# A change to a kernel

A Trainium2 kernel in Tile for eight cores. Each change is traced through the code before it is run; then its result is given, and at the end why.

## The inputs

From the reference program:

~~~python
kernel_name = 'mk_hybrid_d1_jaxref_r8_02353d'
~~~

The reference program's inputs, by name, type and shape, before any split over the cores:

~~~text
L0_attn_a_u: bfloat16 [16, 256, 128]
L0_attn_a_A_log: bfloat16 [64]
L0_attn_a_D: bfloat16 [128]
L0_attn_a_C_re: bfloat16 [128, 64]
L0_attn_a_C_im: bfloat16 [128, 64]
L0_attn_a_log_dt: bfloat16 [128]
L0_attn_b_W_attn: bfloat16 [768, 128]
L0_attn_b_W_proj: bfloat16 [128, 512]
L0_ffn_Wg: bfloat16 [128, 8]
L0_ffn_bg: bfloat16 [8]
L0_ffn_W1: bfloat16 [8, 128, 256]
L0_ffn_b1: bfloat16 [8, 256]
L0_ffn_W2: bfloat16 [8, 256, 128]
L0_ffn_b2: bfloat16 [8, 128]
~~~

## The kernel

This version passes the check below. Parts that the changes do not touch are left out, as marked.

~~~python
import math
import ml_dtypes
import numpy as np
import concourse.bass as bass
import concourse.tile as tile
from concourse import mybir
BF = mybir.dt.bfloat16
F32 = mybir.dt.float32
U32 = mybir.dt.uint32
I32 = mybir.dt.int32
DVE_MASKED = ((0, 0),)
PEAK = 38.0
ACT = mybir.ActivationFunctionType
ALU = mybir.AluOpType
AX = mybir.AxisListType
PE = mybir.EngineType.PE
ENG = mybir.EngineType
bf16 = ml_dtypes.bfloat16
def input_shard_spec():
    return {"L0_attn_a_u": (("core_a", "core_b", "hbm"), None, None)}
def _tables():
    k = np.arange(256)[:, None].astype(np.float64)
# ... lines 23 to 30 left out
    fk = np.tile(fk[None], (4, 1, 1)).reshape(128, 8 * 512)
# ... lines 32 to 45 left out
    py = (p[:, None] == p[None, :] - 16) * (1 - low)[None, :]
# ... lines 47 to 49 left out
def kernel(tc: tile.TileContext, ins: dict, outs: list) -> None:
# ... lines 51 to 58 left out
    with tc.sbuf_pool(name="const", bufs=1) as cp, tc.sbuf_pool(name="work", bufs=1) as wp:
        alog = cp.tile([128, 1], BF, name="alog")
        for h, q in enumerate((nc.scalar, nc.gpsimd)):
            q.dma_start(alog[64 * h:64 * h + 64, :], ins["L0_attn_a_A_log"][:].unsqueeze(1))
        ldt = cp.tile([128, 128], BF, name="ldt")
        nc.sync.dma_start(ldt[:], ins["L0_attn_a_log_dt"][:].partition_broadcast(128))
        nc.scalar.preload_act_table_set("natural_log_exp_and_others")
        xx = cp.tile([128, 2, 2, 128], BF, name="xx")
        nc.sync.dma_start(xx[:].rearrange("p b c m -> p b (c m)"), x_in.rearrange("b (p c) m -> p b (c m)", c=2))
        x = [xx[:, b] for b in range(2)]
        cdup = cp.tile([128, 2, 64], BF, name="cdup")
        nc.scalar.dma_start(cdup[:], ins["L0_attn_a_C_re"][:, :].unsqueeze(1).to_broadcast([128, 2, 64]))
        bfc = cp.tile([128, 704], BF, name="bfc")
# ... lines 72 to 78 left out
        cs = cp.tile([128, 2, 2, 256], BF, name="cs")
        nc.scalar.dma_start(cs[:], cs_d[:, :].rearrange("p (l c k) -> p l c k", l=2, c=2))
        fk = cp.tile([128, 4, 8, 128], BF, name="fk")
        fkv = fk_d[:, :].rearrange("p (c b k) -> p c b k", b=8, c=4)
        nc.sync.dma_start(fk[:, 2:4], fkv[:, 2:4])
        f32c = cp.tile([128, 38], F32, name="f32c")
# ... lines 85 to 90 left out
        dbc = cp.tile([128, 128], BF, name="dbc")
        nc.sync.dma_start(dbc[:], ins["L0_attn_a_D"][:].partition_broadcast(128))
        wa = cp.tile([128, 6, 128], BF, name="wa")
        nc.sync.dma_start(wa[:], ins["L0_attn_b_W_attn"].rearrange("(s o) c -> o s c", o=128))
        wpr = cp.tile([128, 4, 128], BF, name="wpr")
        nc.sync.dma_start(wpr[:], ins["L0_attn_b_W_proj"].rearrange("c (s k) -> c s k", s=4))
        wgr = cp.tile([128, 8], BF, name="wgr")
        nc.sync.dma_start(wgr[:], ins["L0_ffn_Wg"][:, :])
        wgb = cp.tile([128, 8], BF, name="wgb")
        nc.sync.dma_start(wgb[:], ins["L0_ffn_Wg"][127, :].partition_broadcast(128))
        wg = cp.tile([128, 2, 8], BF, name="wg")
        nc.gpsimd.memset(wg[:, 1, :], 0.0)
        nc.sync.dma_start(wg[127:128, 0, :], ins["L0_ffn_bg"][:].unsqueeze(0))
        w1r = cp.tile([128, 8, 256], BF, name="w1r")
        nc.sync.dma_start(w1r[0:127], ins["L0_ffn_W1"][:, 0:127, :].rearrange("e d h -> d e h"))
        w1l = cp.tile([128, 8, 256], BF, name="w1l")
        nc.sync.dma_start(w1l[:], ins["L0_ffn_W1"][:, 127, :].partition_broadcast(128))
        w1 = cp.tile([128, 8, 256], BF, name="w1")
        nc.sync.dma_start(w1[127:128], ins["L0_ffn_b1"][:, :].unsqueeze(0))
        w2 = cp.tile([128, 16, 128], BF, name="w2")
        nc.sync.dma_start(w2[:], ins["L0_ffn_W2"].rearrange("e (c p) d -> p (e c) d", p=128))
        b2 = cp.tile([8, 128], BF, name="b2")
        nc.sync.dma_start(b2[:], ins["L0_ffn_b2"][:, :])
        jv = wp.tile([128, 40], F32, name="jv")
        nc.gpsimd.iota(jv[:, 0:32], [[-8, 32]], base=0, channel_multiplier=0, allow_small_or_imprecise_dtypes=True)
        nc.gpsimd.iota(jv[:, 32:40], [[-1, 8]], base=0, channel_multiplier=0, allow_small_or_imprecise_dtypes=True)
        eps = wp.tile([128, 1], F32, name="eps")
        nc.vector.memset(eps[:], 1e-5)
        warm = wp.tile([128, 512], BF, name="warm")
        nc.vector.memset(warm[:], 0.0)
        unit = wp.tile([128, 512], BF, name="unit")
        nc.gpsimd.memset(unit[:], 1.0)
        kd = wp.tile([128, 8, 4, 32], BF, name="kd")
        nc.vector.memset(kd[:, :, :, 16:32], 0.0)
        vmt = [wp.tile([128, 2, 544], BF, name="vm%d" % b) for b in range(2)]
        vzt = [wp.tile([128, 2, 544], BF, name="vz%d" % b) for b in range(2)]
        vm = [t_[:, :, 0:512].rearrange("p t (j x) -> p t j x", j=4) for t_ in vmt]
        vz = [t_[:, :, 0:512].rearrange("p t (j x) -> p t j x", j=4) for t_ in vzt]
        xnc = {n: wp.tile([128, 2, 128], BF, name=n + "xn") for n in ("m1a", "m1b", "m2a", "m2b")}
        def ln_bn(src, pfx):
            st = wp.tile([128, 2, 6], F32, name=pfx + "st")
            for t in range(2):
                nc.vector.bn_stats(st[:, t, :], src[:, t, :])
            return st
        def ln_aggr(st, pfx):
            mv = wp.tile([128, 2, 2], F32, name=pfx + "mv")
            for t in range(2):
                nc.vector.bn_aggr(mv[:, t, :], st[:, t, :])
            return mv
        def ln_stats(src, pfx):
            return ln_aggr(ln_bn(src, pfx), pfx)
        def ln_rstd(mv, pfx):
            rs = wp.tile([128, 2], F32, name=pfx + "rs")
            nc.scalar.activation(rs[:], mv[:, :, 1], ACT.Ln, bias=eps[:])
            nc.scalar.activation(rs[:], rs[:], ACT.Exp, scale=-0.5)
            return rs
        def after(inst, prev):
            tc.add_manual_dep(inst.ins, prev.ins.name, mybir.DependencyInfo(
                mybir.DependencyClass.NoSync, mybir.DependencyReason.DATA), reason="order")
        half = wp.tile([128, 2, 2], F32, name="half")
        nc.vector.memset(half[:, 0], 0.5)
        nc.vector.memset(half[:, 1], -0.5)
        sd, ri = {}, {}
        def center(src, xn, mv):
            for t in range(2):
                r = nc.vector.tensor_scalar(xn[:, t, 0:127], src[:, t, 0:127], mv[:, t, 0:1], None, ALU.subtract)
            return r
        def spread(mv, xn, pfx, bg):
            sd[pfx] = wp.tile([128, 2], F32, name=pfx + "sd")
            ri[pfx] = wp.tile([128, 2], F32, name=pfx + "ri")
            lv = wp.tile([128, 2], F32, name=pfx + "lv")
            col = xn[:, :, 127:128].rearrange("p t o -> p (t o)")
            if bg:
                nc.vector.tensor_scalar(lv[:], mv[:, :, 1], 1e-5, None, ALU.add)
                r = nc.gpsimd.tensor_tensor(col, lv[:], half[:, 0], ALU.pow)
                after(nc.gpsimd.tensor_tensor(ri[pfx][:], lv[:], half[:, 1], ALU.pow), r)
                nc.gpsimd.tensor_tensor(sd[pfx][:], lv[:], ri[pfx][:], ALU.mult)
            else:
# ... lines 169 to 172 left out
        def pool_rstd(mv, pfx):
            rs = wp.tile([128, 2], F32, name=pfx + "rs")
            nc.vector.tensor_scalar(rs[:], mv[:, :, 1], 1e-5, None, ALU.add)
            nc.gpsimd.tensor_tensor(rs[:], rs[:], half[:, 1], ALU.pow)
            return rs
        def ln_apply(eng, src, dst, mv, rs, m=128, prev=None):
            for t in range(2):
                r = eng.tensor_scalar(dst[:, t, 0:m], src[:, t, 0:m], mv[:, t, 0:1], rs[:, t:t + 1],
                                  ALU.subtract, ALU.mult)
                if prev is not None:
                    after(r, prev)
            return r
        def layernorm(src, dst, pfx, m=128):
            mv = ln_stats(src, pfx)
            ln_apply(nc.vector, src, dst, mv, ln_rstd(mv, pfx), m)
        k1 = wp.tile([128, 4, 128], BF, name="k1")
        x1 = [wp.tile([128, 2, 128], F32, name="x1_%d" % b) for b in range(2)]
        xta1 = wp.tile([128, 256], BF, name="m1axt")
        wpz = wp.tile([128, 2, 4, 128], BF, name="wpz")
        wat = wp.tile([128, 6, 128], BF, name="wat")
        wpt = wp.tile([128, 4, 128], BF, name="wpt")
        with tc.psum_pool(name="ps_k", bufs=1) as pk, tc.manual_schedule(engines={PE, ENG.DVE, ENG.Activation, ENG.Pool}):
            kf = pk.tile([128, 4, 128], F32, name="kf")
            def heat(n):
                for i in range(4 * n):
                    nc.tensor.matmul(kf[:, i % 4], lhsT=warm[:, 0:128], rhs=warm[:, 0:128], start=True, stop=True)
            heat(8)
            nega = wp.tile([128, 1], F32, name="nega")
            dtg = wp.tile([128, 16, 4], F32, name="dtg")
# ... lines 202 to 206 left out
            ar1 = wp.tile([128, 64, 32], F32, name="ar1")
            ar2 = wp.tile([128, 64, 8], F32, name="ar2")
            dtf = dtg[:].rearrange("p g m -> p (g m)").unsqueeze(2)
            e1 = wp.tile([128, 16, 128], BF, name="e1")
            e2 = wp.tile([128, 64, 8], BF, name="e2")
            e2c = wp.tile([128, 16, 4, 8], BF, name="e2c")
            u = wp.tile([128, 2, 2, 128], BF, name="u")
            def ar1_part(eng, q):
                s = slice(16 * q, 16 * q + 16)
                eng.tensor_tensor(ar1[:, s, :], dtf[:, s].to_broadcast([128, 16, 32]),
                                  jv[:, 0:32].unsqueeze(1).to_broadcast([128, 16, 32]), ALU.mult)
            def e1_part(q):
                nc.scalar.activation(e1[:].rearrange("p g x -> p (g x)")[:, 512 * q:512 * q + 512],
                                     ar1[:, 16 * q:16 * q + 16, :].rearrange("p s a -> p (s a)"), ACT.Exp, scale=nega[:])
# ... lines 221 to 231 left out
            ct0 = pk.tile([128, 128], BF, name="tpw")
            nc.tensor.transpose(ct0[:], cdup[:].rearrange("p h n -> p (h n)"), ident)
            heat(8)
            cts = wp.tile([128, 16, 4], BF, name="cts")
# ... lines 236 to 246 left out
            ub = wp.tile([128, 2, 4, 128], BF, name="ub")
            def fwd(b):
                up = pk.tile([128, 4, 128], F32, name="up%d" % b)
                for c in range(4):
                    for lc in range(2):
                        nc.tensor.matmul(up[:, c], lhsT=cs[:, lc, c // 2, (c % 2)::2],
                                         rhs=u[:, b, lc, :], start=(lc == 0), stop=(lc == 1))
                nc.scalar.copy(ub[:, b], up[:])
            for h in range(2):
                ps = slice(64 * h, 64 * h + 64)
                kp = pk.tile([128, 16, 4, 8], F32, name="kp", bufs=2)
# ... lines 258 to 269 left out
            wgd = wp.tile([128, 8], F32, name="wgd")
            pa = [wp.tile([128, 4, 128], BF, name="pa%d" % b) for b in range(2)]
            pb = [wp.tile([128, 4, 128], BF, name="pb%d" % b) for b in range(2)]
            yy = [wp.tile([128, 4, 128], BF, name="yy%d" % b) for b in range(2)]
            dbw = wp.tile([128, 128], F32, name="dbw")
            nc.vector.tensor_scalar(dbw[:], dbc[:], 1.0 / 256, None, ALU.mult)
            kfc = [pk.tile([128, 128], F32, name="kp", bufs=2) for _ in range(2)]
# ... lines 277 to 289 left out
            wps = pk.tile([128, 4, 128], F32, name="up0")
            wpv = wps[:].rearrange("p a b -> p (a b)").bitcast(BF)
            wps2 = pk.tile([128, 4, 128], BF, name="tpw")
# ... lines 293 to 300 left out
            def conv(b, yp):
                for lc in range(2):
                    nc.tensor.matmul(yp[:, lc], lhsT=ident, rhs=x[b][:, lc, :], start=True, stop=False)
                    for c in range(4):
                        nc.tensor.matmul(yp[:, lc], lhsT=cs[:, c % 2, c // 2, lc::2], rhs=yy[b][:, c],
                                         start=False, stop=(c == 3))
                return yp
            for b in range(2):
# ... lines 309 to 318 left out
                    center(yps[0], xnc["m1a"], mva)
                    spread(mva, xnc["m1a"], "m1a", False)
                    heat(2)
                    for t in range(2):
                        nc.tensor.transpose(wps2[:, t, :], xnc["m1a"][:, t, :], ident)
                    nc.scalar.copy(xta1[:].rearrange("p (m t) -> p t m", t=2), wps2[:, 0:2])
                    nc.scalar.copy(x1[0][:], yps[0][:])
                    nc.vector.tensor_tensor(pb[b][:, 0:2], ub[:, b, 0:2], k1[:, 2:4], ALU.mult)
                    nc.vector.tensor_tensor(yy[b][:, 0:2], pa[b][:, 0:2], pa[b][:, 2:4], ALU.subtract)
                    nc.vector.tensor_tensor(yy[b][:, 2:4], pb[b][:, 0:2], pb[b][:, 2:4], ALU.add)
                if b == 0:
                    yps.append(conv(b, pk.tile([128, 2, 128], F32, name="yp0")))
            nc.gpsimd.tensor_tensor(wgd[0:127], wgr[0:127], wgb[0:127], ALU.subtract)
            nc.gpsimd.tensor_copy(wg[0:127, 0, :], wgd[0:127])
            nc.gpsimd.tensor_tensor(wg[0:127, 1, :], wgd[0:127], wg[0:127, 0, :], ALU.subtract)
            for e in range(0, 8, 2):
                nc.gpsimd.tensor_tensor(w1[0:127, e:e + 2], w1r[0:127, e:e + 2], w1l[0:127, e:e + 2], ALU.subtract)
        every = [wp.tile([128, 8, 256], BF, name="every%d" % b) for b in range(2)]
        mine = [wp.tile([128, 2, 128], BF, name="mine%d" % b) for b in range(2)]
        x2 = [wp.tile([128, 2, 128], F32, name="x2_%d" % b) for b in range(2)]
        x3 = [wp.tile([128, 2, 128], F32, name="x3_%d" % b) for b in range(2)]
        scale = 1.0 / math.sqrt(8.0)
        with tc.psum_pool(name="ps", bufs=1, reuse_waits="tile") as pp, tc.manual_schedule(engines={PE}):
            def bank(name, shape=(128, 512), dt=F32, tag="a"):
                return pp.tile(list(shape), dt, tag=tag, name=name, bufs=2 if tag == "a" else 1)
            def big(name, shape):
                return pp.tile(list(shape), F32, tag="st", name=name, bufs=2)
            def heat2(n):
                if "heat" not in res:
                    res["heat"] = big("heat", (128, 2, 512))
                hb = res["heat"]
                for i in range(n):
                    nc.tensor.matmul(hb[:, i % 2], lhsT=warm[:, 0:128], rhs=warm[:], start=True, stop=True)
            def prime(acc):
                nc.tensor.matmul(acc[:].rearrange("p t m -> p (t m)"), lhsT=warm[:, 0:128], rhs=warm[:, 0:256], start=True,
                                 stop=True, skip_group_check=True)
            applied = {}
            res = {}
            tail = []
            def ln_transpose(src, pfx, bg, xn=None, mv=None, split=False, hot=0):
                mv = mv or ln_stats(src, pfx)
                if xn is not None:
                    if bg:
                        spread(mv, xn, pfx, bg)
                    if pfx == "m1b":
                        nm = wp.tile([128, 2], F32, name="m1bnm")
                        nc.vector.tensor_scalar(nm[:], mv[:, :, 0], -1.0, None, ALU.mult)
                        for t in range(2):
                            nc.scalar.activation(xn[:, t, 0:127], src[:, t, 0:127], ACT.Identity, bias=nm[:, t:t + 1])
                        yield
                    else:
                        applied[pfx] = center(src, xn, mv)
                    if not bg:
                        spread(mv, xn, pfx, bg)
                else:
                    xn = wp.tile([128, 2, 128], BF, name=pfx + "xn")
                    rs = pool_rstd(mv, pfx) if bg else ln_rstd(mv, pfx)
                    if split:
                        yield
                    applied[pfx] = ln_apply(nc.vector, src, xn, mv, rs, prev=applied["m1bed"] if pfx == "at0" else None)
                    if pfx == "at0":
                        after(nc.vector.tensor_copy(x2[0][:], src[:]), applied[pfx])
                if hot:
                    heat2(hot)
                for i in range(3 * bg):
                    if pfx == "m2a":
                        hb = bank("hz")
                        nc.tensor.matmul(hb[:], lhsT=warm[:, 0:128], rhs=warm[:], start=True, stop=True)
                    yield
                xt = wp.tile([128, 256], BF, name=pfx + "xt")
                tp = bank(pfx + "tp", (128, 2, 128), BF)
                for t in range(2):
                    nc.tensor.transpose(tp[:, t, :], xn[:, t, :], ident)
                if pfx == "m2b":
                    heat2(2)
                dst = xt[:].rearrange("p (m t) -> p t m", t=2)
                if bg or pfx == "at0":
                    applied[pfx + "xt"] = nc.vector.tensor_copy(dst, tp[:])
                else:
                    nc.scalar.copy(dst, tp[:])
                yield
                return xt
            def moe(xs, xo, pfx, bg, alt=False):
                if pfx == "m1a":
                    xt = xta1
                    yield
                else:
                    xt = yield from ln_transpose(xs, pfx, bg, xnc[pfx], hot=4 if pfx == "m2b" else 0)
                hs, ts, ys = {}, {}, {}
                split = not bg and not alt
                accs = []
                def seed():
                    accs.append(bank(pfx + "acc", (128, 2, 128), tag="v0"))
                    prime(accs[0])
                    nc.vector.tensor_copy(accs[0][:], xs[:])
                sm = bank(pfx + "sm", (128, 2, 8), tag="a" if bg or alt else "v1")
                for t in range(2):
                    for c in range(2):
                        nc.tensor.matmul(sm[:, t, :], lhsT=xt[:, t::2], rhs=wg[:, c, :], start=(c == 0), stop=(c == 1))
                def hidden(g, half=None):
                    if half is None:
                        hp = big(pfx + "hp", (128, 2, 2, 256))
                        h = wp.tile([128, 2, 2, 256], BF, name="h", bufs=4)
                        for i in range(2):
                            for c in range(2):
                                nc.tensor.matmul(hp[:, i, c], lhsT=w1[:, 2 * g + i, c * 128:c * 128 + 128], rhs=xt[:],
                                                 start=True, stop=True)
                        if (pfx, g) == ("m1a", 0):
                            nc.scalar.activation(h[:, 0], hp[:, 0], ACT.Relu)
                            nc.vector.tensor_scalar(h[:, 1], hp[:, 1], 0.0, None, ALU.max)
                        elif alt:
                            for i in range(2):
                                r = nc.scalar.activation(h[:, i], hp[:, i], ACT.Relu)
                                if g > 0:
                                    after(r, applied[pfx + "exp"])
                        else:
                            nc.scalar.activation(h[:], hp[:], ACT.Relu)
                        hs[g] = h
                        return
                    if not half:
                        hs[g] = wp.tile([128, 2, 2, 256], BF, name="h", bufs=4)
                    hp = bank(pfx + "hp", (128, 2, 256))
                    for c in range(2):
                        nc.tensor.matmul(hp[:, c], lhsT=w1[:, 2 * g + half, c * 128:c * 128 + 128], rhs=xt[:],
                                         start=True, stop=True)
                    if (bg and not tail) or (half and not bg):
                        nc.vector.tensor_scalar(hs[g][:, half], hp[:], 0.0, None, ALU.max)
                    else:
                        nc.scalar.activation(hs[g][:, half], hp[:], ACT.Relu)
                def scale_act(g):
                    tm = wp.tile([128, 4, 128], BF, name="tm", bufs=6)
                    y = ys.pop(g)
                    for i in range(2):
                        for t in range(2):
                            nc.scalar.activation(tm[:, 2 * i + t], y[:, i, t], ACT.Copy, scale=comb[:, 2 * g + i, t:t + 1])
                    ts[g] = tm
                def outp(g):
                    tag = "v%d" % (g - 2) if alt and g > 1 else "v1" if not alt and g == 3 - bg else "a"
                    y = bank(pfx + "y", (128, 2, 2, 128), tag=tag)
                    h = hs.pop(g)
                    for i in range(2):
                        for t in range(2):
                            for c in range(2):
                                nc.tensor.matmul(y[:, i, t, :], lhsT=h[:, i, c, t::2],
                                                 rhs=w2[:, 4 * g + 2 * i + c, :], start=(c == 0), stop=(c == 1))
                    ys[g] = y
                def scale_y(g):
                    tm = wp.tile([128, 4, 128], BF, name="tm", bufs=6)
                    r = nc.vector.tensor_tensor(tm[:], ys.pop(g)[:].rearrange("p i t m -> p (i t) m"),
                                            comb[:, 2 * g:2 * g + 2, :].rearrange("p e t -> p (e t)").unsqueeze(2)
                                            .to_broadcast([128, 4, 128]), ALU.mult)
                    ts[g] = tm
                    applied[pfx + "tm"] = r
                    if bg and g > 1:
                        after(r, applied["m2b"])
                pre = split
                m8 = wp.tile([128, 2, 8], F32, name=pfx + "m8")
                ix = wp.tile([128, 2, 8], U32, name=pfx + "ix")
                for t in range(2):
                    nc.vector.max(m8[:, t, :], sm[:, t, :])
                ed = wp.tile([128, 2], F32, name=pfx + "ed")
                nc.vector.tensor_tensor(ed[:], m8[:, :, 1], m8[:, :, 0], ALU.subtract)
                applied[pfx + "ed"] = nc.vector.tensor_tensor(ed[:], ed[:], ri[pfx][:], ALU.mult)
                if not bg:
                    applied[pfx + "exp"] = nc.scalar.activation(ed[:], ed[:], ACT.Exp)
                if split:
                    hidden(0, 0)
                    hidden(0, 1)
                for t in range(2):
                    nc.vector.max_index(ix[:, t, :], m8[:, t, :], sm[:, t, :])
                ixf = wp.tile([128, 2, 2], F32, name=pfx + "ixf")
                nc.vector.tensor_copy(ixf[:], ix[:, :, 0:2])
                oh = wp.tile([128, 2, 2, 8], F32, name=pfx + "oh")
                nc.vector.tensor_tensor(oh[:].rearrange("p t i e -> p (t i) e"),
                                        io8.unsqueeze(1).to_broadcast([128, 4, 8]),
                                        ixf[:].rearrange("p t i -> p (t i)").unsqueeze(2).to_broadcast([128, 4, 8]),
                                        ALU.is_equal)
                if bg:
                    hidden(0, 0)
                    yield
                    hidden(0, 1)
                    yield
                    nc.scalar.activation(ed[:], ed[:], ACT.Exp)
                    hidden(1, 0)
                elif not split:
                    hidden(0)
                    yield
                    hidden(1)
                    yield
                else:
                    yield
                    hidden(1)
                    yield
                if alt:
                    hidden(2)
                    outp(0)
                    yield
                sp = wp.tile([128, 2], F32, name=pfx + "sp")
                nc.vector.scalar_tensor_tensor(sp[:], ed[:], 1.0, sd[pfx][:], ALU.add, ALU.mult)
                w01 = wp.tile([128, 2], F32, name=pfx + "w01")
                nc.vector.reciprocal(w01[:], sp[:])
                tw = wp.tile([128, 2, 8], F32, name=pfx + "tw")
                for t in range(2):
                    r = nc.vector.scalar_tensor_tensor(tw[:, t], oh[:, t, 1], ed[:, t:t + 1], oh[:, t, 0], ALU.mult, ALU.add)
                    if alt:
                        after(r, applied["at0xt"])
                comb = wp.tile([128, 8, 2], F32, name=pfx + "comb")
                nc.vector.tensor_tensor(comb[:].rearrange("p e t -> p t e"), tw[:],
                                        w01[:].unsqueeze(2).to_broadcast([128, 2, 8]), ALU.mult)
                cbb = wp.tile([128, 2, 8], BF, name=pfx + "cbb")
                nc.vector.tensor_tensor(cbb[:], comb[:].rearrange("p e t -> p t e"),
                                        sd[pfx][:].unsqueeze(2).to_broadcast([128, 2, 8]), ALU.mult)
                def comb_t():
                    ctp = bank(pfx + "ctp", (8, 2, 128), BF, tag="a" if bg or alt else "v1")
                    for t in range(2):
                        nc.tensor.transpose(ctp[:, t, :], cbb[:, t, :], ident)
                    cbt = wp.tile([8, 2, 128], BF, name=pfx + "cbt")
                    (nc.scalar.copy if bg else nc.vector.tensor_copy)(cbt[:], ctp[:])
                    return cbt
                def acc_b2():
                    for t in range(2):
                        nc.tensor.matmul(acc[:, t], lhsT=cbt[:, t, :], rhs=b2[:], start=(t == 0 and not split), stop=False,
                                         skip_group_check=True)
                def pair(k, a, b):
                    if (a, b) == (0, 1):
                        r = wp.tile([128, 4, 128], BF, name="tm", bufs=6)
                        nc.gpsimd.tensor_tensor(r[:], ts[a][:], ts[b][:], ALU.add)
                        ts[k] = r
                def acc_g(g):
                    for i in range(2):
                        nc.tensor.matmul(acc[:].rearrange("p t m -> p (t m)"), lhsT=ident,
                                         rhs=ts[g][:, 2 * i:2 * i + 2].rearrange("p t m -> p (t m)"),
                                         start=False, stop=(g == 3 and i == 1), skip_group_check=True)
                if bg:
                    for g in range(2):
                        yield
                        outp(g)
                        scale_y(g)
                        if g == 1:
                            pair(0, 0, 1)
                        yield
                        hidden(g + 1, 1)
                        yield
                        hidden(g + 2, 0)
                    yield
                    hidden(3, 1)
                    yield
                    outp(2)
                    yield
                    cbt = comb_t()
                    outp(3)
                    yield
                    scale_y(2)
                    scale_y(3)
                    yield
                    acc = bank(pfx + "acc", (128, 2, 128), tag="v0")
                    acc_b2()
                    acc_g(0)
                    for g in (2, 3):
                        yield
                        acc_g(g)
                    yield
                else:
                    if not alt:
                        hidden(2)
                        outp(0)
                    if pfx == "m1a":
                        seed()
                    scale_y(0)
                    if not alt:
                        yield
                    hidden(3)
                    yield
                    cbt = comb_t()
                    outp(1)
                    scale_y(1)
                    if not alt:
                        outp(2)
                    yield
                    if alt:
                        outp(2)
                        scale_y(2)
                        pair(0, 0, 1)
                        yield
                        outp(3)
                        scale_y(3)
                        yield
                    if split:
                        acc = accs[0]
                    else:
                        acc = bank(pfx + "acc", (128, 2, 128), tag="a" if alt else "v0")
                    if not alt:
                        scale_act(2)
                        outp(3)
                        scale_y(3)
                    acc_b2()
                    acc_g(0)
                    yield
                    if not alt:
                        acc_g(1)
                    acc_g(2)
                    yield
                    acc_g(3)
                if pfx == "m1a":
                    res[pfx] = acc
                    yield
                    return
                if split:
                    nc.vector.tensor_copy(xo[:, 0], acc[:, 0])
                    nc.scalar.copy(xo[:, 1], acc[:, 1])
                    yield
                    return
                r = nc.vector.tensor_tensor(xo[:], xs[:], acc[:], ALU.add)
                yield
            def last():
                pfx, xn, acc = "m2b", xnc["m2b"], res["op"]
                mv = ln_stats(acc, pfx)
                applied[pfx] = center(acc, xn, mv)
                spread(mv, xn, pfx, False)
                heat2(2)
                run(bg2, 1)
                xt = wp.tile([128, 256], BF, name="m2bxt")
                tp = bank("m2btp", (128, 2, 128), BF)
                for t in range(2):
                    nc.tensor.transpose(tp[:, t, :], xn[:, t, :], ident)
                run(bg2, 1)
                nc.scalar.copy(xt[:].rearrange("p (m t) -> p t m", t=2), tp[:])
                def mid():
                    run(bg2)
                    run(send(0))
                experts(pfx, xt, acc, dict(hy=res["heat"], y0=res["spare"], tag5="v0"), mid)
                nc.vector.tensor_copy(mine[1][:], acc)
            def experts(pfx, xt, acc, spots, mid, early_=lambda: None):
                sm = bank(pfx + "sm", (128, 2, 8), tag="v1")
                for t in range(2):
                    for c in range(2):
                        nc.tensor.matmul(sm[:, t, :], lhsT=xt[:, t::2], rhs=wg[:, c, :], start=(c == 0), stop=(c == 1))
                hy = spots["hy"]
                hs = wp.tile([128, 8, 2, 256], BF, name="hs")
                def up(e, dst):
                    for c in range(2):
                        nc.tensor.matmul(dst[:, c], lhsT=w1[:, e, c * 128:c * 128 + 128], rhs=xt[:], start=True, stop=True)
                def two(ap):
                    return ap.rearrange("p (c n) -> p c n", c=2)
# ... lines 663 to 666 left out
                m8 = wp.tile([128, 2, 8], F32, name=pfx + "m8")
                ix = wp.tile([128, 2, 8], U32, name=pfx + "ix")
                for t in range(2):
                    nc.vector.max(m8[:, t, :], sm[:, t, :])
                ed = wp.tile([128, 2], F32, name=pfx + "ed")
# ... lines 672 to 681 left out
                ixf = wp.tile([128, 2, 2], F32, name=pfx + "ixf")
                nc.vector.tensor_copy(ixf[:], ix[:, :, 0:2])
                oh = wp.tile([128, 2, 2, 8], F32, name=pfx + "oh")
# ... lines 685 to 688 left out
                sp = wp.tile([128, 2], F32, name=pfx + "sp")
                nc.vector.scalar_tensor_tensor(sp[:], ed[:], 1.0, sd[pfx][:], ALU.add, ALU.mult)
                w01 = wp.tile([128, 2], F32, name=pfx + "w01")
                nc.vector.reciprocal(w01[:], sp[:])
                tw = wp.tile([128, 2, 8], F32, name=pfx + "tw")
                for t in range(2):
                    nc.vector.scalar_tensor_tensor(tw[:, t], oh[:, t, 1], ed[:, t:t + 1], oh[:, t, 0], ALU.mult, ALU.add)
                comb = wp.tile([128, 8, 2], F32, name=pfx + "comb")
# ... lines 697 to 702 left out
                ts = [wp.tile([128, 4, 128], BF, name="tm", bufs=6) for _ in range(2)]
                def down(g, y):
                    yv = y.rearrange("p (i t m) -> p i t m", i=2, t=2)
                    for i in range(2):
                        for t in range(2):
                            for c in range(2):
                                nc.tensor.matmul(yv[:, i, t, :], lhsT=hs[:, 2 * g + i, c, t::2],
                                                 rhs=w2[:, 4 * g + 2 * i + c, :], start=(c == 0), stop=(c == 1))
                    return yv
                def scaled(g, yv, es=(0, 1)):
                    n = len(es)
                    nc.vector.tensor_tensor(ts[g][:, 2 * es[0]:2 * es[0] + 2 * n],
                                            yv[:, es[0]:es[0] + n].rearrange("p i t m -> p (i t) m"),
                                            comb[:, 2 * g + es[0]:2 * g + es[0] + n, :].rearrange("p e t -> p (e t)")
                                            .unsqueeze(2).to_broadcast([128, 2 * n, 128]), ALU.mult)
                y = down(0, spots["y0"] if "y0" in spots else bank(pfx + "y", (128, 512), tag="v1")[:])
                scaled(0, y)
                cbb = wp.tile([128, 2, 8], BF, name=pfx + "cbb")
# ... lines 721 to 731 left out
                rs = [wp.tile([128, 2, 128], BF, name=pfx + "rs%d" % g) for g in range(2)]
# ... lines 733 to 737 left out
                cbt = wp.tile([8, 2, 128], BF, name=pfx + "cbt")
# ... lines 739 to 741 left out
                for e in (5, 6, 4, 7):
                    if e == 4 or (xb and e == 6):
                        yb = two((hy if e == 4 else xb)[:, 1])[:, :, 0:128]
                    else:
# ... lines 746 to 750 left out
                    tl[e] = wp.tile([128, 2, 128], BF, name="tl", bufs=4)
# ... lines 752 to 767 left out
            qmm = {}
            def late_q():
                nc.vector.tensor_copy(qt[0][:, 2:4], qmm[0](1)[:])
                yield
            def diag(ap):
                return ap.rearrange("p (j y) -> p j y", j=4)[:, :, 0:128].rearrange(
                    "p j (c e) -> p j c e", c=4)[:, :, :, 0:8]
            def prep(b, bg):
                pfx = "at%d" % b
                xt = yield from ln_transpose(x2[b] if bg else res["m1a"], pfx, bg, split=not bg)
                xta[b] = xt
                xz = wp.tile([128, 2, 64], BF, name="xz%d" % b)
                nc.gpsimd.tensor_copy(xz[:], xt[:].rearrange("p (c h m) -> p c h m", c=2, h=2)[:, :, 0, :])
                qt[b] = wp.tile([128, 4, 256], BF, name="qt%d" % b)
                kt[b] = wp.tile([128, 8, 256], BF, name="kt%d" % b)
                kb = kbs[b] = wp.tile([128, 256], BF, name="kb%d" % b)
                kp = bank("kps", (128, 256), tag="a" if bg else "v1")
                nc.tensor.matmul(kp[:], lhsT=wat[:, 4, :], rhs=xt[:], start=True, stop=True)
                def q_mm(sp, b=b, xt=xt):
                    qp = bank("qps", (128, 2, 256))
                    for s in range(2):
                        nc.tensor.matmul(qp[:, s], lhsT=wat[:, 2 * sp + s, :], rhs=xt[:], start=True, stop=True)
                    return qp
                qmm[b] = q_mm
                if bg:
                    nc.vector.tensor_copy(kb[:], kp[:])
                    nc.vector.tensor_copy(qt[b][:, 0:2], q_mm(0)[:])
                    for i in (0, 4):
                        nc.vector.tensor_scalar(kt[b][:, i, :], kb[:], hm[:, i:i + 1], None, ALU.mult)
                    yield
                    nc.vector.tensor_copy(qt[b][:, 2:4], q_mm(1)[:])
                    yield
                else:
                    nc.scalar.copy(qt[b][:, 0:2], q_mm(0)[:])
                    for i in (0, 4):
                        nc.vector.tensor_scalar(kt[b][:, i, :], kp[:], hm[:, i:i + 1], None, ALU.mult)
                    nc.vector.tensor_copy(kb[:], kp[:])
                    yield
                    hb = bank("hz", tag="v0")
                    for _ in range(2):
                        nc.tensor.matmul(hb[:], lhsT=warm[:, 0:128], rhs=warm[:], start=True, stop=True)
                for i in (1, 5):
                    nc.vector.tensor_scalar(kt[b][:, i, :], kb[:], hm[:, i:i + 1], None, ALU.mult)
                yield
                vp = bank("vps", (128, 3, 128), tag="a" if bg else "v1")
                for t in range(2):
                    nc.tensor.matmul(vp[:, t, :], lhsT=xt[:, 128 * t:128 * t + 128], rhs=wat[:, 5, :], start=True, stop=True)
                nc.tensor.matmul(vp[:, 2, :], lhsT=xz[:].rearrange("p c m -> p (c m)"), rhs=wat[:, 5, :], start=True, stop=True)
                def heads(ap):
                    return ap.rearrange("p (c j d) -> p j c d", c=4, j=4)
                for t in range(2):
                    nc.vector.tensor_copy(diag(vmt[b][:, t]), heads(vp[:, t]))
                for z in range(2):
                    ps = slice(64 * z, 64 * z + 64)
                    prepped[b] = nc.vector.tensor_copy(diag(vzt[b][ps, z]), heads(vp[ps, 2]))
                for i in (2, 6, 3, 7):
                    nc.gpsimd.tensor_tensor(kt[b][:, i, :], kb[:], hm[:, i:i + 1].to_broadcast([128, 256]), ALU.mult)
                ctm[b] = wp.tile([128, 2, 4, 256], BF, name="ctm%d" % b)
                yield
            mx = wp.tile([128, 2, 2], F32, name="mx")
            def guard(b):
                with tc.high_priority(offset=-300):
                    r = nc.vector.tensor_reduce(mx[:, b, 0:1], qt[b][:], AX.XY, ALU.max, apply_absolute_value=True)
                after(r, prepped[1] if b else applied["m1btm"])
                with tc.high_priority(offset=-300):
                    r = nc.vector.tensor_reduce(mx[:, b, 1:2], kbs[b][:], AX.X, ALU.max, apply_absolute_value=True)
                after(r, prepped[1] if b else applied["m1btm"])
                yield
            flag = wp.tile([1, 1], I32, name="flag")
            def verdict():
                bd = wp.tile([128, 2], BF, name="bd")
                nc.vector.tensor_tensor(bd[:], mx[:, :, 0], mx[:, :, 1], ALU.mult)
                yield
                yield
                bt = bank("bt", (1, 2, 128))
                for b in range(2):
                    nc.tensor.matmul(bt[:, b], lhsT=bd[:, b:b + 1], rhs=blk, start=True, stop=True)
                pk_ = wp.tile([1, 1], F32, name="pk_")
                nc.vector.tensor_reduce(pk_[:], bt[:].rearrange("p b n -> p (b n)"), AX.X, ALU.max)
                nc.vector.tensor_scalar(pk_[:], pk_[:], PEAK / scale, None, ALU.is_le)
                nc.vector.tensor_copy(flag[:], pk_[:])
                yield
            def exact_attention(pending):
                nc.vector.tensor_copy(x3[0][:], x2[0][:])
                vt = [wp.tile([128, 2, 128], BF, name="vt%d" % b) for b in range(2)]
                ob = [wp.tile([128, 2, 512], BF, name="ob%d" % b) for b in range(2)]
# ... lines 854 to 859 left out
                with tc.For_i(0, 16, 1) as h:
                    for b in range(2):
                        km = wp.tile([128, 256], BF, name="km", bufs=2)
                        nc.vector.tensor_scalar(km[:], kbs[b][:], h16[:, bass.ds(h, 1)], None, ALU.mult)
                        with tc.For_i(0, 4, 1) as g:
                            for t in range(2):
# ... lines 866 to 868 left out
                                sm = wp.tile([128, 256], F32, name="ssm", bufs=2)
# ... lines 870 to 872 left out
                                nm = wp.tile([128, 4], F32, name="snm", bufs=2)
                                nc.vector.tensor_reduce(nm[:, 0:1], sm[:], AX.X, ALU.max)
                                nc.vector.tensor_scalar(nm[:, 1:2], nm[:, 0:1], -scale, None, ALU.mult)
                                pe_ = wp.tile([128, 256], BF, name="spe", bufs=2)
# ... lines 877 to 882 left out
                                ptt = wp.tile([128, 2, 128], BF, name="sptt", bufs=2)
# ... lines 884 to 890 left out
                with tc.For_i(0, 4, 1) as g:
                    for b in range(2):
                        for t in range(2):
                            tp = bank("sot", (128, 128), BF)
                            nc.tensor.transpose(tp[:], ob[b][:, t, bass.ds(g * 128, 128)], ident)
                            ot = wp.tile([128, 128], BF, name="sot_", bufs=2)
# ... lines 897 to 915 left out
            def scores(b, sp, j, pi):
                q2 = qt[b][:, 2 * sp:2 * sp + 2, :]
                if True:
                    cr = [(ci, slice(64 * ci, 64 * ci + 64), dict(skip_group_check=True, tile_position=(64 * ci, 0)))
                          for ci in range(2)]
                    if j < 4:
# ... lines 922 to 933 left out
                        pt = wp.tile([128, 2, 2, 256], BF, name="pt", bufs=10)
                    else:
                        st = big("stz", (128, 2, 4, 2, 64))
                        pre = (b, sp) not in DVE_MASKED
                        if pre:
                            for z in range(2):
# ... lines 940 to 943 left out
                        for jj in range(4):
                            for z in range(2):
                                for ci, r, kw in cr:
                                    nc.tensor.matmul(st[64 * z:64 * z + 64, ci, jj],
                                                     lhsT=kt[b][r, 4 * pi + jj, 128 * z:128 * z + 64],
                                                     rhs=q2[r, :, 128 * z:128 * z + 64], start=not pre, stop=not pre or jj == 3,
                                                     skip_group_check=True, tile_position=(64 * ci, 64 * z))
                        pt = wp.tile([128, 2, 4, 2, 64], BF, name="pt", bufs=10)
                    sl = "p a b c -> p (a b c)" if j < 4 else "p a b c d -> p (a b c d)"
                    nc.scalar.activation(pt[:].rearrange(sl), st[:].rearrange(sl), ACT.Exp, scale=scale)
                    if j == 4 and pre:
                        pass
                    elif j == 4:
# ... lines 957 to 964 left out
            def pvs(b, sp, j, pts):
                zf = (b, sp) == (1, 1)
                if j == (4 if zf else 0):
                    oacc[b, sp] = [pp.tile([128, 2, 256], F32, name="v%d" % t) for t in range(2)]
                bk = oacc[b, sp]
                def mm(i, kk, c, q, rhs, start, stop):
                    o = slice(32 * c, 32 * c + 32)
                    nc.tensor.matmul(bk[i][o, :, q], lhsT=kk[:, o], rhs=rhs, start=start, stop=stop,
                                     skip_group_check=True, tile_position=(0, 32 * c))
                if j < 4:
                    for c in range(4):
                        mm(j // 2, vm[b][:, 0, j], c, slice(64, 256), pts[c % 2][:, c // 2, :, 64:256], j == 0 and not zf, False)
                    for c in range(4):
                        mm(j // 2, vm[b][:, 1, j], c, slice(192, 256), pts[c % 2][:, c // 2, :, 0:64], False, j == 3)
                else:
                    for jj in range(4):
                        for z in range(2):
                            for c in range(4):
                                mm(jj // 2, vz[b][:, z, jj], c, slice(128 * z, 128 * z + 64), pts[c % 2][:, c // 2, jj],
                                   jj in (0, 2) and z == 0 and (zf or jj == 2), jj == 1 and z == 1)
                if j in (1 if zf else 4, 3):
                    i = int(j == 3)
                    if i == 0:
                        late[:] = [wp.tile([128, 2, 256], BF, name="ob", bufs=4) for _ in range(2)]
# ... lines 989 to 995 left out
            def closing(pz, p2, p3):
                tail.append(1)
                opx = big("op", (128, 2, 512))
                res["op"] = opx[:, 0, 0:256].rearrange("p (t m) -> p t m", t=2)
# ... lines 1000 to 1006 left out
                def add(lhs, c, q, rhs, stop=False):
                    nc.tensor.matmul(sums[32 * c:32 * c + 32, :, q], lhsT=lhs, rhs=rhs, start=False, stop=stop,
                                     skip_group_check=True, tile_position=(0, 32 * c))
# ... lines 1010 to 1013 left out
                for j, pts in ((2, p2[3]), (3, p3[3])):
                    if j == 2:
                        pvs(*p2)
                    for t, q, k in ((0, slice(64, 256), slice(64, 256)), (1, slice(192, 256), slice(0, 64))):
                        for c in range(4):
                            add(onej[:, 32 * j:32 * j + 32], c, q, pts[c % 2][:, c // 2, :, k], j == 3 and t == 1)
                pvs(*p3)
                finish(sums)
                run(bg2, 1)
            fin = []
            def finish(sums=None):
                while fin:
                    b, sp, ob, parts = fin.pop()
                    if True:
                        early = sums is not None
                        if not early:
                            sums = bank("sums", (128, 2, 256))
                        rc = wp.tile([128, 2, 256], F32, name="rc", bufs=2)
                        rb = wp.tile([128, 2, 256], BF, name="rb", bufs=2)
# ... lines 1033 to 1044 left out
            onej = wp.tile([128, 160], BF, name="onej")
            onez = wp.tile([128, 2, 160], BF, name="onez")
# ... lines 1047 to 1051 left out
            def attention(bs, lag):
                pend = []
                for b in bs:
                    for sp in range(2):
                        for j in (4, 0, 1, 2, 3) if (b, sp) == (1, 1) else (0, 1, 4, 2, 3):
                            p0 = scores(b, sp, j, 0)
                            if not fin or fin[0][:2] != (0, 1):
                                finish()
                            while len(pend) >= lag + ((b, sp) == (0, 0)):
# ... lines 1061 to 1065 left out
                            if (b, sp, j) == (1, 0, 0):
                                pvs(*pend.pop(0))
                            elif fin and fin[0][:2] == (0, 1):
                                finish()
                            flight[:] = [pt for e in pend for pt in e[3]]
                            yield b, sp, j
                closing(zs[0], *pend)
            def proj(b, sps):
                op = bank("op", (128, 2, 128)) if b == 0 else res["op"]
                n = 0
                for sp in sps:
                    for s in (2 * sp, 2 * sp + 1):
                        for t in range(2):
                            for k in range(2):
                                nc.tensor.matmul(op[:, t, :], lhsT=ctm[b][:, k, s, t::2], rhs=wpz[:, k, s, :],
                                                 start=n == 0 and b == 0, stop=n > 8 * len(sps) - 5 and k == 1, skip_group_check=True)
                                n += 1
                        if n < 8 * len(sps) and (sps == (0,) or s == 1):
                            yield
                if b:
                    return
                nc.vector.tensor_tensor(x3[b][:], (x3 if sps == (1,) else x2)[b][:], op[:], ALU.add)
                if sps != (1,):
                    yield
            def send(b):
                o = out.rearrange("(r b) (p c) m -> b p r (c m)", b=2, c=2)[b]
                cuts = (0, 128) if b == 0 else (0, 32, 64, 96, 128)
                parts = [slice(lo, up) for lo, up in zip(cuts, cuts[1:])]
                with tc.collective(replica_groups=[list(range(8))], shared_outs=[every[b][:]], sems=len(parts)) as cc:
                    for ps, sem in zip(parts, cc.sems):
                        cc.remote_dma_broadcast_einops(every[b][ps], mine[b][ps].rearrange("p t m -> p (t m)"),
                                                       remote_sem=sem, repeat="R p f -> S p R f")
                    for i, (ps, sem) in enumerate(zip(parts, cc.sems)):
                        cc.wait_inc(sem, 16, acquire=[every[b][ps]])
                        (nc.sync, nc.scalar)[i % 2].dma_start(o[ps], every[b][ps])
                yield
            def chain(*gs):
                for g in gs:
                    yield from g
            def run(g, n=10 ** 9):
                for _ in range(n):
                    try:
                        next(g)
                    except StopIteration:
                        return False
                return True
            def pause(n):
                for _ in range(n):
                    yield
            mB = moe(x1[1], x2[1], "m1b", False, True)
            pA = prep(0, False)
            acc0 = bank("m1aacc", (128, 2, 128), tag="v0")
            prime(acc0)
            nc.scalar.copy(acc0[:], x1[0][:])
            res["m1a"] = acc0[:]
            def mid0():
                yp = big("yp1", (128, 2, 2, 128))
                nc.vector.tensor_copy(x1[1][:], conv(1, yp[:, 0])[:])
            hy0 = big("m1ahp", (128, 2, 512))
            experts("m1a", xta1, res["m1a"], dict(hy=hy0, tag5="v1"), mid0, lambda: run(mB, 1))
            for b in range(2):
                for tl in (vmt[b][:, 0], vmt[b][:, 1]):
                    for lo in (16, 256):
                        nc.gpsimd.memset(tl[:, lo:lo + 272].rearrange("p (j y) -> p j y", j=2)[:, :, 0:128].rearrange(
                            "p j (c e) -> p j c e", c=4)[:, :, :, 0:8], 1.0)
                for z in range(2):
                    for lo in (16, 256):
                        nc.gpsimd.memset(vzt[b][64 * z:64 * z + 64, z, lo:lo + 272].rearrange("p (j y) -> p j y", j=2)
                                         [:, :, 0:128].rearrange("p j (c e) -> p j c e", c=4)[:, :, :, 0:8], 1.0)
            for i in range(2):
                for k in range(4):
                    after(nc.gpsimd.tensor_scalar(wpz[:, i, k], wpt[:, k], f32c[:, 36 + i:37 + i], None, ALU.mult),
                          applied["m1ars"])
            for g, n in ((pA, 1), (mB, 3), (pA, 1), (mB, 1), (pA, 1), (mB, 1)):
                with tc.high_priority(offset=400 if g is pA else 0):
                    run(g, n)
            done = []
            def mark(g):
                yield from g
                done.append(1)
            bg1 = chain(pA, mB, late_q(), mark(prep(1, True)), guard(1), pause(1), verdict())
            bg2 = chain(pause(1), proj(0, (1,)), moe(x3[0], mine[0], "m2a", True))
            bg = bg1
            pp0 = proj(0, (0,))
            for n, at in enumerate(attention((0, 1), 2)):
                with tc.high_priority(offset=200):
                    run(bg, 1 if n == 0 else at[:3] != (1, 1, 3))
                    while at == (0, 1, 3) and not done:
                        run(bg1, 1)
                if at == (0, 0, 3, 0):
                    run(guard(0))
                if at in ((0, 1, 2), (0, 1, 3)):
                    run(pp0, 1)
                if at == (1, 0, 1):
                    run(bg1)
                    ok = nc.values_load(flag[0:1, 0:1], min_val=0, max_val=1)
                    with tc.If(ok == 0, preferred_fallthrough_block=False):
                        exact_attention(list(flight))
                    bg = bg2
            pB = proj(1, (0, 1))
            run(pB, 1)
            run(bg2, 1)
            run(pB)
            run(bg2, 1)
            last()
            run(send(1))
~~~

## The check

Each version is built for the chip and then run in the instruction-level simulator with its race detector on. The run must end, and the outputs must be finite and agree with the reference within bounds. A version can fail by a data race, a semaphore race, a deadlock, NaN or inf, wrong values, a read of memory that it has not written, or a refusal by the build. The simulator fills memory that was never written with NaN and refuses most reads of bytes that still belong to an earlier tile. Tile gives a tile its slot at its first write; tiles of one tag take their slots in the order in which the code first writes them, while other ready work may be reordered; a deadlock over slots is found when the kernel is built.

## Change 1, to the kernel above

~~~diff
--- before.py
+++ after.py
@@ -380,7 +380,7 @@
                         after(nc.vector.tensor_copy(x2[0][:], src[:]), applied[pfx])
                 if hot:
                     heat2(hot)
-                for i in range(3 * bg):
+                for i in range((3 if pfx == "m2a" else 1) * bg):
                     if pfx == "m2a":
                         hb = bank("hz")
                         nc.tensor.matmul(hb[:], lhsT=warm[:, 0:128], rhs=warm[:], start=True, stop=True)
@@ -441,7 +441,7 @@
                     for c in range(2):
                         nc.tensor.matmul(hp[:, c], lhsT=w1[:, 2 * g + half, c * 128:c * 128 + 128], rhs=xt[:],
                                          start=True, stop=True)
-                    if (bg and not tail) or (half and not bg):
+                    if alt or (bg and not tail) or (half and not bg):
                         nc.vector.tensor_scalar(hs[g][:, half], hp[:], 0.0, None, ALU.max)
                     else:
                         nc.scalar.activation(hs[g][:, half], hp[:], ACT.Relu)
@@ -587,11 +587,14 @@
                     scale_y(0)
                     if not alt:
                         yield
-                    hidden(3)
+                        hidden(3)
                     yield
                     cbt = comb_t()
                     outp(1)
                     scale_y(1)
+                    for i in range(2 * alt):
+                        yield
+                        hidden(3, i)
                     if not alt:
                         outp(2)
                     yield
~~~

### Trace

1. The diff, hunk by hunk.
   - Hunk 1: the idle `yield`s in `ln_transpose` for background callers become 3 for `m2a` and 1 otherwise. `at1` drops from 3 to 1.
   - Hunk 2: a half `hidden` of an `alt` moe (`m1b` only) uses VectorE. It reads a bank of tag "a" and writes `hs[g][:, half]`.
   - Hunk 3: for `alt`, `hidden(3)` (tag "st") leaves its place. Two `yield; hidden(3, i)` pairs follow `scale_y(1)`, using tag "a".

2. Hunk 2 operands. `hp` is [128,2,256] fp32, 2 KiB, one bank. VectorE may read PSUM and writes bf16 to SBUF, which is legal. `half=0` allocates `hs[3]` through `if not half`; `half=1` fills the rest, with w1 rows 6 and 7. `outp(3)` reads it two resumes later. Tag "h" has 4 bufs and m1b uses four. This closes.

3. Resumes of `m1b` before attention. Yields 1 and 2 are in `ln_transpose`, 3 and 4 follow `hidden(0)` and `hidden(1)`, and 5 follows `outp(0)`. Yield 6 follows `scale_y(0)`. The experts call runs `lambda: run(mB, 1)` and the loop runs 3+1+1, so mB stands at yield 6. The calls of `early_` are in left-out lines. Since `after(r, applied["at0xt"])` runs in resume 6 and needs pA's second resume, at most two calls are possible. One is taken here.

4. pA has 5 yields (split, xt, kb, kt 1/5, vp), and 3 are used before attention.

5. Attention yields. The body is partly left out, but `at == (0, 0, 3, 0)` shows a four-entry yield besides the printed `yield b, sp, j`, and `pts[c % 2]` needs pi 0 and 1. This points to two yields per j. With order 0,1,4,2,3, (0,0,3,0) is the 9th yield. Call R1, R2, ... the `run(bg, 1)` after each.

6. Could `outp(2)` on tag v0 fall behind the accumulator's first write and deadlock the in-order PE? With lag 3 for (0,0), `pvs(0,0,0)` comes at the fourth j, after R6. New schedule: R1 and R2 are pA; R3 `comb_t`, `outp(1)`; R4 `hidden(3,0)`; R5 `hidden(3,1)`; R6 `outp(2)` on v0; R7 `outp(3)` on v1. So `outp(2)` comes just before `pvs(0,0,0)`. For j=0 and 1 pvs writes only `bk[0]`, so v1 is first written later still, at j=4. No cycle appears.

7. Tag "a" in R3 to R5 holds ctp, y1, hp, hp. Each has a VectorE reader already issued with ready inputs, so the two slots rotate.

8. What follows mB in `bg1`? It is `late_q()`, which writes `qt[0][:, 2:4]`. Nothing else printed writes those columns; `prep(0, False)` writes only `qt[b][:, 0:2]`.
   - Old: R3 reaches yield 7, R4 8, R5 9, R6 10, R7 11, R8 12 (the `xo` add), and R9 runs `late_q`.
   - New: two more yields, so R8 reaches 12, R9 13, R10 14, and R11 runs `late_q`.

9. Who reads `qt[0][:, 2:4]` first? At the 9th yield, after R9, `run(guard(0))` issues `tensor_reduce(mx[:, b, 0:1], qt[b][:], ...)` over all four planes. In the old version `late_q` ran in that same iteration just before it, which also confirms the count. In the new one it is traced two resumes later. Tile derives dependencies from trace order, so the reduce gets no edge from a writer that comes afterwards; the later copy waits on the reduce instead.

10. A second reader: `scores(0, 1, 0, 0)` takes `qt[b][:, 2:4]` after R10, also before R11. With `early_` called twice, `late_q` lands at R10, still after the guard.

11. Does hunk 1 compensate? The two removed yields lie in `ln_transpose` of `at1`, after `late_q` in the chain. Transposes of `at1` stay at R13, so later stages are realigned, but `late_q` is not moved back.

12. Weighing. The slot order and new operands hold. The certain fault is that `guard(0)`, and then the (0,1) scores, read planes 2 and 3 of `qt0` before anything writes them. `qt0` is a bufs=1 tile whose first write covers only planes 0 and 1, so the build has a slot for it and need not object. The forecast is a read of never-written memory in simulation; NaN on the way is the alternative label.

Verdict before the run: it reads memory that it has not written, or goes out of bounds (chance of passing: 5 in 100).

### Result

The version read memory that it had not written, or went out of bounds.

~~~text
concourse.bass_interp.WorkerFailure: Worker process crashed during simulation: 1 (exit code 1), 2 (exit code 1), 3 (exit code 1), 4 (exit code 1), 5 (exit code 1), 6 (exit code 1), 7 (exit code 1), 8 (exit code 1)
Worker 1 raised RuntimeError: Attempt to read data for sbuf tensor qt0_774 (id: 127) accessed memory that's partially uninitialized
(The other workers' errors are in this exception's `raised`, and on stderr.)
~~~

## Trying a fix

Step 9 found this fault. The message's `qt0_774` is the tile `qt0`, whose planes `[:, 2:4]` `guard(0)` reduces two resumes before `late_q` writes them. The repair must trace that copy before both the guard and step 10's scores, without delaying `outp(2)`; running it directly before `guard(0)` does so, with `pause(1)` keeping its place in `bg1`.

~~~diff
--- before.py
+++ after.py
@@ -1147,5 +1147,5 @@
                 yield from g
                 done.append(1)
-            bg1 = chain(pA, mB, late_q(), mark(prep(1, True)), guard(1), pause(1), verdict())
+            bg1 = chain(pA, mB, pause(1), mark(prep(1, True)), guard(1), pause(1), verdict())
             bg2 = chain(pause(1), proj(0, (1,)), moe(x3[0], mine[0], "m2a", True))
             bg = bg1
@@ -1157,4 +1157,6 @@
                         run(bg1, 1)
                 if at == (0, 0, 3, 0):
+                    with tc.high_priority(offset=200):
+                        run(late_q())
                     run(guard(0))
                 if at in ((0, 1, 2), (0, 1, 3)):
~~~

The copy into planes 2 and 3 now precedes `guard(0)` and `scores(0, 1, 0, 0)` in the trace, so both depend on it. The new risk is tag "a": `m1bacc` holds one of its two slots from R8 to R10, and `qps` now comes between. The other slot is free after the VectorE readers of `hp`, and `qps` has its own reader. Later stages keep their resumes. A second fault in left-out lines remains possible. Chance of passing: 86 in 100.

The patched version passed the check.

The run confirms that the planes of `qt0` are written before their readers; the patched version was not run on a chip. The patch cures the fault and keeps both halves of `hidden(3, i)`. Its price is an empty resume at `pause(1)`, whose need no run tested alone. "two resumes before" and the span "from R8 to R10" rest on left-out lines: both assume one `early_` call, and the first also assumes two yields per j.

## Why change 1 failed

The deciding rule is how Tile tracks dependencies: it orders by the traced accesses, so a read must be traced after its writer. Before the change, the shorter m1b protected these lines: its last resume left `late_q()` in the chain early enough for a guard that is tied to a fixed attention yield. A chip would be harmed (not run): the guard would judge leftover bytes, and the (0,1) scores would likely use them as q.

The trace in hindsight. The forecast reached the real cause; steps 8 and 9 decided it. Step 9 overreaches in "which also confirms the count": one or two `early_` calls both put the old `late_q` at or before R9, so only at least one is confirmed. The count of one (step 3), the two yields per j (step 5) and the pops behind step 6's pvs timing rested on left-out lines. The result fits the guard's reduce as the reader, but names no instruction. The conclusions of steps 6 and 7 also hold: a deadlock over slots is found at the build, the failing version was built and simulated, and the patched version passes with the same m1b code. The exact pop timing in step 6 stays unconfirmed.

To carry over. When a change adds, removes or moves `yield`s in a generator chained ahead of others, recount at which resume each later generator's writes are traced, and compare that with every reader triggered by a fixed position such as `at == (0, 0, 3, 0)`.
